# A change to a kernel

A Trainium2 kernel in Tile. Each change is traced through the code before it is run; then its result is given, and at the end why.

## The inputs

From the reference program:

~~~python
kernel_name = 'mk_gnn_resnorm_d2_gnn_r8_4a3870'
~~~

The reference program's inputs, by name, type and shape:

~~~text
x: float32 [12500, 64]
src: int32 [200000]
dst: int32 [200000]
edge_attr_32: float32 [200000, 32]
edge_type_8: int32 [200000]
L0_gnn_u: float32 [16, 32]
L0_gnn_W1: float32 [192, 64]
L0_gnn_b1: float32 [64]
L0_gnn_W2: float32 [160, 64]
L0_gnn_b2: float32 [64]
L1_gnn_fc_weight: float32 [8, 64, 64]
L1_gnn_attn_weight: float32 [8, 128, 1]
~~~

## The kernel

This version passes the check below.

~~~python
from contextlib import ExitStack
import concourse.bass as bass
import concourse.tile as tile
from concourse import mybir
from concourse._compat import with_exitstack
from concourse.bass import ds
from concourse.masks import make_identity
F32 = mybir.dt.float32
BF16 = mybir.dt.bfloat16
I32 = mybir.dt.int32
AF = mybir.ActivationFunctionType
OP = mybir.AluOpType
AX = mybir.AxisListType
ENG = mybir.EngineType
PSUM = bass.MemoryType.PSUM
N, E, D, DE, NR = 12500, 200000, 64, 32, 8
P = 125
NT = N // P
KS = 4
RE = KS * P
S = 2
K = S * KS
NC = E // P
NRUN = E // RE
NG = NRUN // S
RQ = 4
W = 96
NWIN = (N + W - 1) // W
LATE = 1
NS = NG + LATE
NQ1 = 4
Q = 3 * NR + 1
C = D + 1
EPS = 1e-5
@with_exitstack
def gnn_kernel(ctx: ExitStack, tc, x, xT, src, dstp, dst, et, eaT, u, W1, b1, W2, b2, fc, aw, out):
    nc = tc.nc
    consts = ctx.enter_context(tc.tile_pool(name="consts", bufs=1))
    keep = ctx.enter_context(tc.tile_pool(name="keep", bufs=1))
    dram = ctx.enter_context(tc.tile_pool(name="dram", bufs=1, space=bass.MemoryType.DRAM))
    fixed = ctx.enter_context(tc.tile_pool(name="fixed", bufs=1, space=PSUM))
    a_tab = dram.tile([N + W, D], F32, name="a_tab")
    b_tab = dram.tile([N, D], F32, name="b_tab")
    z_tab = dram.tile([N * NR, D + 1], F32, name="z_tab")
    d_tab = dram.tile([N + W, Q], BF16, name="d_tab")
    x1_tab = dram.tile([N, D], F32, name="x1_tab")
    bases = dram.tile([3, NRUN], F32, name="bases")
    rel_tab = dram.tile([NRUN, RE], BF16, name="rel_tab")
    ident = consts.tile([128, 128], F32, name="ident")
    make_identity(nc, ident)
    none = consts.tile([P, 1], F32, name="none")
    nc.vector.memset(none, 0.0)
    eps = consts.tile([P, 1], F32, name="eps")
    nc.vector.memset(eps, EPS)
    iota = consts.tile([128, 128], F32, name="iota")
    nc.gpsimd.iota(iota, pattern=[[1, 128]], base=0, channel_multiplier=0,
                   allow_small_or_imprecise_dtypes=True)
    iota_p = consts.tile([128, 1], F32, name="iota_p")
    nc.gpsimd.iota(iota_p, pattern=[[0, 1]], base=0, channel_multiplier=1,
                   allow_small_or_imprecise_dtypes=True)
    minus_p = consts.tile([128, 1], F32, name="minus_p")
    nc.vector.tensor_scalar_mul(minus_p, iota_p, -1.0)
    steps = consts.tile([P, NWIN], F32, name="steps")
    nc.gpsimd.iota(steps, pattern=[[W, NWIN]], base=0, channel_multiplier=0,
                   allow_small_or_imprecise_dtypes=True)
    firsts = consts.tile([P, NT], F32, name="firsts")
    nc.gpsimd.iota(firsts, pattern=[[P, NT]], base=0, channel_multiplier=0,
                   allow_small_or_imprecise_dtypes=True)
    paces = consts.tile([1, NS], F32, name="paces")
    nc.gpsimd.iota(paces, pattern=[[P, NS]], base=0, channel_multiplier=0,
                   allow_small_or_imprecise_dtypes=True)
    ones_row = consts.tile([1, W], BF16, name="ones_row")
    nc.vector.memset(ones_row, 1.0)
    psc = fixed.tile([128, 512], F32, name="psc")
    nc.vector.tensor_copy(psc[:, :128], iota)
    iota_n, iota_r = psc[:P, :W], psc[:P, :NR]
    w1x = consts.tile([D, 2, D], F32, name="w1x")
    nc.sync.dma_start(w1x, W1[0:2 * D, :].rearrange("(s i) o -> i s o", s=2))
    w1u = consts.tile([DE, D], F32, name="w1u")
    nc.sync.dma_start(w1u, W1[2 * D + DE:, :])
    w2x = consts.tile([2 * D, D], F32, name="w2x")
    nc.sync.dma_start(w2x, W2[0:2 * D, :])
    w2u = consts.tile([DE, D], F32, name="w2u")
    nc.sync.dma_start(w2u, W2[2 * D:, :])
    u0 = consts.tile([DE, 1], F32, name="u0")
    nc.sync.dma_start(u0, u[0:1, :].rearrange("o c -> c o"))
    c1 = consts.tile([P, D], F32, name="c1")
    nc.sync.dma_start(c1, b1.partition_broadcast(P))
    c2 = consts.tile([P, D], F32, name="c2")
    nc.sync.dma_start(c2, b2.partition_broadcast(P))
    fcw = consts.tile([D, NR, D], F32, name="fcw")
    nc.scalar.dma_start(fcw, fc.rearrange("r i o -> i r o"))
    wsd = consts.tile([D, 2, NR], F32, name="wsd")
    src_i = keep.tile([P, NC], I32, name="src_i")
    nc.scalar.dma_start(src_i, src)
    et_i = keep.tile([P, NC], I32, name="et_i")
    nc.scalar.dma_start(et_i, et)
    dst_i = keep.tile([P, NC], I32, name="dst_i")
    nc.scalar.dma_start(dst_i, dstp)
    rel = keep.tile([P, NC], F32, name="rel")
    base_b = keep.tile([P, NRUN], F32, name="base_b")
    row_i = keep.tile([P, NC], I32, name="row_i")
    nc.vector.scalar_tensor_tensor(row_i, src_i, float(NR), et_i, OP.mult, OP.add)
    base_row = keep.tile([1, NRUN], I32, name="base_row")
    count_row = keep.tile([1, NRUN], I32, name="count_row")
    runs_more = keep.tile([1, 1], I32, name="runs_more")
    slot_row = keep.tile([1, NS + 1], I32, name="slot_row")
    dqs = []
    for j in range(2):
        t = keep.tile([P, Q], BF16, name=f"dq{j}")
        nc.vector.memset(t[:, 3 * NR:], 1.0)
        dqs.append(t)
    nodes = ctx.enter_context(ExitStack())
    npool = nodes.enter_context(tc.tile_pool(name="nodes", bufs=1))
    xa = npool.tile([2 * D, N + W], F32, name="xa")
    nc.gpsimd.memset(xa[D:, :], 0.0)
    for j in range(4):
        s = slice(j * (N // 4), (j + 1) * (N // 4))
        nc.sync.dma_start(xa[:D, s], xT[:, s])
    aws = []
    for j in range(4):
        t = npool.tile([128, S, D], F32, name=f"aw{j}")
        for s in range(S):
            nc.scalar.dma_start(t[W:, s, :], W1[2 * D:2 * D + DE, :])
        aws.append(t)
    with (
        tc.tile_pool(name="pre", bufs=1) as pre,
        tc.tile_pool(name="pre2", bufs=2) as pre2,
        tc.tile_pool(name="pre_ps", bufs=2, space=PSUM) as pps,
    ):
        for c, wu in ((c1, w1u), (c2, w2u)):
            ps = pps.tile([P, 4, 2 * D], F32, tag="ab", name="ps_c")
            nc.tensor.matmul(ps[:, 0, :D], u0.to_broadcast([DE, P]), wu, start=True, stop=True)
            nc.vector.tensor_add(c, c, ps[:, 0, :D])
        for j in range(NT // 4):
            ps = pps.tile([P, 4, 2 * D], F32, tag="ab", name="ps_ab")
            for i in range(4):
                t = j * 4 + i
                nc.tensor.matmul(ps[:, i, :], xa[:D, t * P:(t + 1) * P], w1x, start=True, stop=True)
            a_s = pre2.tile([P, 4, D], F32, name="a_s", bufs=4)
            b_s = pre2.tile([P, 4, D], F32, name="b_s", bufs=4)
            nc.scalar.copy(b_s, ps[:, :, D:])
            nc.vector.tensor_add(a_s, ps[:, :, :D], c1[:, None, :].to_broadcast([P, 4, D]))
            rows = slice(j * 4 * P, (j + 1) * 4 * P)
            nc.sync.dma_start(b_tab[rows, :].rearrange("(i p) d -> p i d", p=P), b_s)
            nc.scalar.dma_start(a_tab[rows, :].rearrange("(i p) d -> p i d", p=P), a_s)
        zero = pre.tile([W, D], F32, name="zero")
        nc.vector.memset(zero, 0.0)
        nc.scalar.dma_start(a_tab[N:, :], zero)
        zero_q = pre.tile([W, Q], BF16, name="zero_q")
        nc.vector.memset(zero_q, 0.0)
        nc.scalar.dma_start(d_tab[N:, :], zero_q)
        NQ = NRUN // RQ
        dg = pre.tile([NQ, RQ, RE], I32, name="dg")
        nc.sync.dma_start(dg, dst.rearrange("(q r) e -> q r e", r=RQ))
        low = pre.tile([NQ, RQ], F32, name="low")
        nc.vector.tensor_reduce(low, dg, AX.X, OP.min)
        nc.sync.dma_start(bases[0].rearrange("(q r) -> q r", r=RQ), low)
        dr = pre.tile([NQ, RQ, RE], BF16, name="dr")
        nc.vector.tensor_sub(dr, dg, low.unsqueeze(2).to_broadcast([NQ, RQ, RE]))
        nc.sync.dma_start(rel_tab.rearrange("(q r) e -> q r e", r=RQ), dr)
        high = pre.tile([NQ, RQ], F32, name="high")
        nc.vector.tensor_reduce(high, dg, AX.X, OP.max)
        nc.vector.tensor_sub(high, high, low)
        past = pre.tile([NQ, RQ, NWIN], F32, name="past")
        nc.vector.tensor_tensor(past, steps[:NQ, None, :].to_broadcast([NQ, RQ, NWIN]),
                                high.unsqueeze(2).to_broadcast([NQ, RQ, NWIN]), OP.is_le)
        count = pre.tile([NQ, RQ], F32, name="count")
        nc.vector.tensor_reduce(count, past, AX.X, OP.add)
        nc.sync.dma_start(bases[1].rearrange("(q r) -> q r", r=RQ), count)
        begun = pre.tile([NQ, RQ, NT], F32, name="begun")
        nc.vector.tensor_tensor(begun, firsts[:NQ, None, :].to_broadcast([NQ, RQ, NT]),
                                low.unsqueeze(2).to_broadcast([NQ, RQ, NT]), OP.is_le)
        at = pre.tile([NQ, RQ], F32, name="at")
        nc.vector.tensor_reduce(at, begun, AX.X, OP.add)
        nc.vector.tensor_scalar(at, at, -1.0, float(P), OP.add, OP.mult)
        nc.sync.dma_start(bases[2].rearrange("(q r) -> q r", r=RQ), at)
        both = pre.tile([1, 3, NRUN], F32, name="both")
        nc.sync.dma_start(both, bases.rearrange("(o s) r -> o s r", o=1))
        nc.vector.tensor_copy(base_row, both[:, 0, :])
        nc.vector.tensor_copy(count_row, both[:, 1, :])
        more = pre.tile([1, 1], F32, name="more")
        nc.vector.tensor_reduce(more, both[:, 1, :], AX.X, OP.max)
        one = pre.tile([1, 1], F32, name="one")
        nc.vector.tensor_scalar(one, more, 1.5, None, OP.is_lt)
        nc.vector.tensor_scalar(more, more, 1.5, float(NRUN), OP.is_ge, OP.mult)
        nc.vector.tensor_copy(runs_more, more)
        lo = [pre.tile([1, 2 * NS], F32, name=f"lo{i}") for i in range(2)]
        for t in lo:
            nc.vector.memset(t, float(N))
        nc.vector.tensor_reduce(lo[0][:, :NG - 1], both[:, 2, S:].rearrange("o (g s) -> o g s", s=S), AX.X, OP.min)
        step = 1
        while step < NS:
            nc.vector.tensor_tensor(lo[1][:, :NS], lo[0][:, :NS], lo[0][:, step:step + NS], OP.min)
            lo.reverse()
            step *= 2
        up = [pre.tile([1, 2 * NS], F32, name=f"up{i}") for i in range(2)]
        for t in up:
            nc.vector.memset(t, float(P))
        nc.vector.scalar_tensor_tensor(up[0][:, NS:], lo[0][:, :NS], one, paces, OP.mult, OP.subtract)
        step = 1
        while step < NS:
            nc.vector.tensor_tensor(up[1][:, NS:], up[0][:, NS:], up[0][:, NS - step:2 * NS - step], OP.min)
            up.reverse()
            step *= 2
        done = pre.tile([1, NS], F32, name="done")
        nc.vector.scalar_tensor_tensor(done, up[0][:, NS:], float(P), paces, OP.min, OP.add)
        nc.vector.tensor_copy(slot_row[:, NS:], done[:, NS - 1:])
        nc.vector.tensor_scalar(slot_row[:, :NS], done, -float(P), 0.0, OP.add, OP.max)
        nc.sync.dma_start(base_b, bases[0].partition_broadcast(P))
        nc.vector.tensor_sub(
            rel.rearrange("p (r k) -> p r k", k=KS), dst_i.rearrange("p (r k) -> p r k", k=KS),
            base_b.unsqueeze(2).to_broadcast([P, NRUN, KS]))
        for s in range(2):
            awb = pre2.tile([D, NR, D], F32, name="awb")
            nc.scalar.dma_start(awb, aw[:, s * D:(s + 1) * D].partition_broadcast(D))
            nc.vector.tensor_mul(awb, awb, fcw)
            nc.vector.tensor_reduce(wsd[:, s, :], awb, AX.X, OP.add)
    def window_of(row, at, *engines):
        return nc.values_load(row[0:1, at], engines=engines, min_val=0, max_val=N - 1,
                              skip_runtime_bounds_check_because="a destination, so a node")
    def each_window(body):
        last = nc.values_load(runs_more[0:1, 0:1], min_val=0, max_val=NRUN)
        with tc.For_i(0, last) as r:
            n = nc.values_load(count_row[0:1, ds(r, 1)], min_val=1, max_val=NWIN)
            with tc.For_i(1, n) as w:
                body(r, w)
    def spread(psum, row, n):
        ps = psum.tile([W, n, 512], F32, name="ps_row")
        for s in range(n):
            nc.tensor.matmul(ps[:, s, :RE], ones_row, row[:, s, :], start=True, stop=True)
        return ps[:, :, :RE]
    def choose(work, rel_of, n):
        oh = work.tile([P, n * KS, W], F32, name="oh")
        nc.vector.tensor_tensor(oh, iota_n[:, None, :].to_broadcast([P, n * KS, W]),
                                rel_of.unsqueeze(2).to_broadcast([P, n * KS, W]), OP.is_equal)
        return oh
    def further(work, r, w):
        chunks = ds(r * KS, KS)
        idx = work.tile([P, KS], I32, name="x_idx")
        nc.vector.tensor_copy(idx, src_i[:, chunks])
        rl = work.tile([P, KS], F32, name="x_rel")
        nc.vector.tensor_scalar(rl, dst_i[:, chunks], base_b[:, ds(r, 1)], None, OP.subtract)
        nc.vector.tensor_scalar(rl, rl, steps[:, ds(w, 1)], None, OP.subtract)
        row_i = work.tile([1, RE], I32, name="x_row_i")
        nc.sync.dma_start(row_i, dst[ds(r, 1), :])
        nc.vector.tensor_scalar(row_i, row_i, base_b[0:1, ds(r, 1)], None, OP.subtract)
        row = work.tile([1, 1, RE], BF16, name="x_row")
        nc.vector.tensor_scalar(row[:, 0, :], row_i, steps[0:1, ds(w, 1)], None, OP.subtract)
        base = nc.s_assert_within(
            window_of(base_row, ds(r, 1), ENG.DVE, ENG.SP) + w * W, 0, N - 1,
            skip_runtime_bounds_check_because="the window holds a destination of the run")
        return idx, rl, row, base
    def sum0(work, psum, n, idx, rel_of, row_of, ea_of, wins_of, aw_t):
        row = row_of()
        cb = work.tile([128, n, RE], F32, name="cb", bufs=4)
        nc.sync.dma_start(cb[W:, :, :], ea_of.rearrange("r c e -> c r e"))
        for s, b in enumerate(wins_of(ENG.SP)):
            nc.sync.dma_start(aw_t[:W, s, :], a_tab[ds(b, W), :])
        bg = work.tile([P, n * KS, D], F32, name="bg", bufs=4)
        for k in range(n * KS):
            nc.gpsimd.indirect_dma_start(
                out=bg[:, k, :], out_offset=None, in_=b_tab[:, :],
                in_offset=bass.IndirectOffsetOnAxis(ap=idx[:, k:k + 1], axis=0))
        yield
        ps_row = spread(psum, row, n)
        yield
        nc.vector.tensor_scalar(cb[:W, :, :], ps_row, iota_p[:W], None, OP.is_equal)
        yield
        pm = psum.tile([P, n * KS, D], F32, name="pm")
        for k in range(n * KS):
            s, i = divmod(k, KS)
            nc.tensor.matmul(pm[:, k, :], cb[:, s, i * P:(i + 1) * P], aw_t[:, s, :], start=True, stop=True)
        oh = choose(work, rel_of, n)
        yield
        msg = work.tile([P, n * KS, D], F32, name="msg")
        nc.vector.tensor_add(msg, pm, bg)
        nc.scalar.activation(msg, msg, AF.Relu)
        yield
        pa = psum.tile([128, n, W], F32, name="pa")
        for k in range(n * KS):
            s, i = divmod(k, KS)
            nc.tensor.matmul(pa[D:, s, :], msg[:, k, :], oh[:, k, :], start=(i == 0), stop=(i == KS - 1))
        yield
        wins = wins_of(ENG.DVE)
        yield
        for s, b in enumerate(wins):
            mine = xa[D:, ds(b, W)]
            nc.vector.tensor_add(mine, mine, pa[D:, s, :])
    def parts(work, v, to, shape):
        rest = work.tile(shape, F32, name="rest")
        nc.vector.tensor_copy(to(0), v)
        nc.vector.tensor_sub(rest, v, to(0))
        nc.vector.tensor_copy(to(1), rest)
        nc.vector.tensor_sub(to(2), rest, to(1))
    def finish0(work, psum, n0_of, dq):
        n0 = n0_of(ENG.DVE)
        yield
        xs = work.tile([2 * D, P], F32, name="xs")
        nc.vector.tensor_copy(xs, xa[:, ds(n0, P)])
        n0 = n0_of(ENG.SP)
        xn = work.tile([P, D], F32, name="xn")
        nc.sync.dma_start(xn, x[ds(n0, P), :])
        yield
        po = psum.tile([P, D], F32, name="po")
        nc.tensor.matmul(po, xs, w2x, start=True, stop=True)
        yield
        y = work.tile([P, D], F32, name="y")
        nc.vector.tensor_add(y, po, c2)
        nc.vector.scalar_tensor_tensor(y, y, 0.0, xn, OP.max, OP.add)
        st = work.tile([P, nc.vector.BN_STATS_DIM], F32, name="ln_st")
        nc.vector.bn_stats(out=st, in_=y)
        mv = work.tile([P, nc.vector.BN_AGGR_DIM], F32, name="ln_mv")
        nc.vector.bn_aggr(out=mv, in_=st)
        v = work.tile([P, 1], F32, name="ln_v1")
        nc.scalar.activation(v, mv[:, 1:2], AF.Sqrt, bias=eps)
        yield
        nc.vector.reciprocal(v, v)
        x1 = work.tile([P, D], F32, name="x1")
        nc.vector.tensor_scalar(x1, y, mv[:, 0:1], v, OP.subtract, OP.mult)
        nc.sync.dma_start(x1_tab[ds(n0, P), :], x1)
        yield
        px = psum.tile([D, P], F32, name="px")
        nc.tensor.transpose(px, x1, ident[:P, :P])
        yield
        x1T = work.tile([D, P], F32, name="x1T")
        nc.vector.tensor_copy(x1T, px)
        yield
        pz = psum.tile([P, NR, D], F32, name="pz")
        nc.tensor.matmul(pz, x1T, fcw, start=True, stop=True)
        yield
        pw = psum.tile([P, D], F32, name="pw")
        nc.tensor.matmul(pw[:, :2 * NR], x1T, wsd.rearrange("d s r -> d (s r)"), start=True, stop=True)
        yield
        z = work.tile([P, NR, D + 1], F32, name="z")
        nc.scalar.copy(z[:, :, :D], pz)
        nc.vector.tensor_copy(z[:, :, D], pw[:, :NR])
        nc.sync.dma_start(
            z_tab[ds(n0 * NR, P * NR), :].rearrange("(p r) c -> p (r c)", r=NR),
            z.rearrange("p r c -> p (r c)"))
        parts(work, pw[:, NR:2 * NR], lambda i: dq[:, i * NR:(i + 1) * NR], [P, NR])
        nc.sync.dma_start(d_tab[ds(n0, P), :], dq)
    def slot(i):
        return lambda engine: nc.values_load(
            slot_row[0:1, i:i + 1], engines=[engine], min_val=0, max_val=N - P,
            skip_runtime_bounds_check_because="the first node of a tile")
    def row_load(work, g):
        def load():
            row = work.tile([1, S, RE], BF16, name="row", bufs=4)
            nc.sync.dma_start(row, rel_tab[g * S:(g + 1) * S, :].rearrange("(o s) e -> o s e", o=1))
            return row
        return load
    def wins_load(g):
        return lambda engine: [window_of(base_row, slice(g * S + s, g * S + s + 1), engine) for s in range(S)]
    def all_of(pieces):
        for _ in pieces:
            pass
    class Banks:
        def __init__(self, pool, tags={}, **bufs):
            self.pool, self.tags, self.bufs = pool, tags, bufs
        def tile(self, shape, dt, name):
            return self.pool.tile(shape, dt, name=name, tag=self.tags.get(name, name), bufs=self.bufs.get(name, 1))
    groups, slots = {}, {}
    def group(g):
        if 0 <= g < NG:
            next(groups[g], None)
    def node(i):
        if 0 <= i < NS:
            next(slots[i], None)
    with (
        tc.tile_pool(name="l0", bufs=2) as work,
        tc.tile_pool(name="l0_ps", bufs=1, space=PSUM) as pool,
        tc.manual_schedule(),
    ):
        psum = Banks(pool, {"po": "small", "pw": "small"})
        for i in range(-3, NS + 2):
            g = i + 3
            if g < NG:
                c = slice(g * K, (g + 1) * K)
                groups[g] = sum0(work, psum, S, src_i[:, c], rel[:, c], row_load(work, g),
                                 eaT[g * S:(g + 1) * S], wins_load(g), aws[g % 4])
            if 0 <= i < NS:
                slots[i] = finish0(work, psum, slot(i), dqs[i % 2])
            group(i + 3)
            node(i - 2)
            group(i)
            node(i - 1)
            node(i - 2)
            group(i)
            group(i + 2)
            group(i)
            node(i)
            node(i - 1)
            node(i - 2)
            node(i - 1)
            group(i)
            node(i)
            node(i - 1)
            group(i + 3)
            group(i + 1)
            node(i)
    with (
        tc.tile_pool(name="r0", bufs=1) as work,
        tc.tile_pool(name="r0_ps", bufs=1, space=PSUM) as psum,
    ):
        def more0(r, w):
            idx, rl, row, base = further(work, r, w)
            all_of(sum0(work, psum, 1, idx, rl, lambda: row, eaT[ds(r, 1)], lambda engine: [base], aws[0]))
        each_window(more0)
    with (
        tc.tile_pool(name="r0n", bufs=1) as work,
        tc.tile_pool(name="r0n_ps", bufs=1, space=PSUM) as psum,
    ):
        begin = nc.values_load(slot_row[0:1, NS:], min_val=0, max_val=N)
        with tc.For_i(begin, N, P) as n0:
            at = nc.s_assert_within(n0, 0, N - P, skip_runtime_bounds_check_because="the first node of a tile")
            all_of(finish0(work, psum, lambda engine: at, dqs[0]))
    nodes.close()
    late = ctx.enter_context(tc.tile_pool(name="late", bufs=1))
    acc = late.tile([C, N + W], F32, name="acc")
    top = late.tile([C, N + W], F32, name="top")
    for t in (acc, top):
        nc.scalar.copy(t, none[:D + 1].to_broadcast([C, N + W]))
    def sum1(work, psum, n, idx, rel_of, et_of, row_of, wins_of):
        row = row_of()
        dw = work.tile([W, n, Q], BF16, name="dw", bufs=4)
        for s, b in enumerate(wins_of(ENG.SP)):
            nc.sync.dma_start(dw[:, s, :], d_tab[ds(b, W), :])
        zg = work.tile([P, n * KS, C], F32, name="zg", bufs=4)
        for k in range(n * KS):
            nc.gpsimd.indirect_dma_start(
                out=zg[:, k, :], out_offset=None, in_=z_tab[:, :],
                in_offset=bass.IndirectOffsetOnAxis(ap=idx[:, k:k + 1], axis=0))
        yield
        off = work.tile([W, n, RE], BF16, name="off")
        for s in range(n):
            ps_row = psum.tile([W, 512], F32, name="ps_row")
            nc.tensor.matmul(ps_row[:, :RE], ones_row, row[:, s, :], start=True, stop=True)
            nc.scalar.activation(off[:, s, :], ps_row[:, :RE], AF.Abs, bias=minus_p[:W])
            yield
        ohT = work.tile([W, n, RE], BF16, name="ohT", bufs=3)
        nc.scalar.activation(ohT, off, AF.Relu, bias=1.0, scale=-1.0)
        yield
        oh = choose(work, rel_of, n)
        yield
        pq = psum.tile([P, n * KS, Q + 4], F32, name="pq")
        for k in range(n * KS):
            s, i = divmod(k, KS)
            nc.tensor.matmul(pq[:, k, :Q], ohT[:, s, i * P:(i + 1) * P], dw[:, s, :], start=True, stop=True)
        yield
        er = work.tile([P, n * KS, NR], F32, name="er")
        nc.vector.tensor_tensor(er, iota_r[:, None, :].to_broadcast([P, n * KS, NR]),
                                et_of.unsqueeze(2).to_broadcast([P, n * KS, NR]), OP.is_equal)
        ed = work.tile([P, n * KS, 3, NR], F32, name="ed")
        nc.vector.tensor_tensor(ed, pq[:, :, :3 * NR].rearrange("p k (j r) -> p k j r", j=3),
                                er.unsqueeze(2).to_broadcast([P, n * KS, 3, NR]), OP.mult)
        e = work.tile([P, n * KS], F32, name="e")
        nc.vector.tensor_reduce(e, ed.rearrange("p k j r -> p k (j r)"), AX.X, OP.add)
        yield
        nc.vector.tensor_add(e, e, zg[:, :, D])
        nc.vector.scalar_tensor_tensor(e, e, 0.0, pq[:, :, 3 * NR], OP.max, OP.mult)
        pt = psum.tile([128, n * (W + P)], F32, name="pt")
        tp = pt[:P, :n * W].rearrange("p (s w) -> p s w", s=n)
        tt = pt[:W, n * W:].rearrange("p (s e) -> p s e", s=n)
        t = work.tile([P, n, W], F32, name="t")
        for i in range(KS):
            for s in range(n):
                k = s * KS + i
                to = t if i == KS - 1 else tp
                if i == 0:
                    nc.vector.tensor_scalar(to[:, s, :], oh[:, k, :], e[:, k:k + 1], None, OP.mult)
                else:
                    nc.vector.scalar_tensor_tensor(to[:, s, :], oh[:, k, :], e[:, k:k + 1], tp[:, s, :],
                                                   OP.mult, OP.max)
        for s in range(n):
            nc.tensor.transpose(tt[:, s, :], t[:, s, :], ident[:P, :P])
        yield
        m = work.tile([W, n], F32, name="m")
        nc.vector.tensor_reduce(m, tt, AX.X, OP.max)
        mq = work.tile([W, n, 3], BF16, name="mq")
        parts(work, m, lambda i: mq[:, :, i], [W, n])
        yield
        for k in range(n * KS):
            s, i = divmod(k, KS)
            nc.tensor.matmul(pq[:, k, Q:Q + 3], ohT[:, s, i * P:(i + 1) * P], mq[:, s, :], start=True, stop=True)
        yield
        em = work.tile([P, n * KS], F32, name="em")
        nc.vector.tensor_reduce(em, pq[:, :, Q:Q + 3], AX.X, OP.add)
        nc.vector.tensor_sub(e, e, em)
        wz = work.tile([P, n * KS, C], F32, name="wz")
        nc.scalar.activation(pq[:, :, Q + 3], e, AF.Exp)
        nc.scalar.activation(wz[:, :, D], e, AF.Exp)
        yield
        nc.vector.tensor_mul(wz[:, :, :D], zg[:, :, :D], pq[:, :, Q + 3:].to_broadcast([P, n * KS, D]))
        yield
        pb = psum.tile([C, n, 512], F32, name="pb")[:, :, :4 * W].rearrange("c s (j w) -> c s j w", j=4)
        ph = pb[:, :, 3, :]
        for s in range(n):
            nc.tensor.matmul(pb[:, s, 0, :], m[:, s:s + 1].to_broadcast([W, C]), ident[:W, :W],
                             start=True, stop=True)
        for k in range(n * KS):
            s, i = divmod(k, KS)
            nc.tensor.matmul(ph[:, s, :], wz[:, k, :], oh[:, k, :], start=(i == 0), stop=(i == KS - 1))
        yield
        wins = wins_of(ENG.DVE)
        yield
        d = work.tile([C, n, W], F32, name="d")
        for s, b in enumerate(wins):
            most = top[:, ds(b, W)]
            nc.vector.tensor_sub(d[:, s, :], most, pb[:, s, 0, :])
            nc.vector.tensor_max(most, most, pb[:, s, 0, :])
        r = work.tile([C, 2, n, W], F32, name="r")
        fe = work.tile([C, n, W], F32, name="fe")
        nc.scalar.activation(r[:, 0, :, :], d, AF.Relu)
        nc.scalar.activation(fe, r[:, 0, :, :], AF.Exp, scale=-1.0)
        nc.scalar.activation(r[:, 1, :, :], d, AF.Relu, scale=-1.0)
        nc.scalar.activation(pb[:, :, 1, :], r[:, 1, :, :], AF.Exp, scale=-1.0)
        yield
        for s, b in enumerate(wins):
            mine = acc[:, ds(b, W)]
            nc.vector.tensor_mul(pb[:, s, 2, :], ph[:, s, :], fe[:, s, :])
            nc.vector.tensor_mul(mine, mine, pb[:, s, 1, :])
            nc.vector.tensor_add(mine, mine, pb[:, s, 2, :])
    def finish1(work, psum, n0_of, y, mv):
        n0 = n0_of(ENG.DVE)
        yield
        own = work.tile([C, P], F32, name="own")
        nc.vector.tensor_copy(own, acc[:, ds(n0, P)])
        n0 = n0_of(ENG.SP)
        xn = work.tile([P, D], F32, name="xn1")
        nc.sync.dma_start(xn, x1_tab[ds(n0, P), :])
        yield
        pl = psum.tile([P, C], F32, name="pl")
        nc.tensor.transpose(pl, own, ident[:C, :C])
        yield
        den = work.tile([P, 1], F32, name="den")
        nc.vector.tensor_scalar_max(den, pl[:, D:], 1e-30)
        nc.vector.reciprocal(den, den)
        nc.vector.scalar_tensor_tensor(y, pl[:, :D], den, xn, OP.mult, OP.add)
        st = work.tile([P, nc.vector.BN_STATS_DIM], F32, name="ln_st")
        nc.vector.bn_stats(out=st, in_=y)
        nc.vector.bn_aggr(out=mv, in_=st)
    def scale1(work, n0s_of, y, mv):
        n = len(n0s_of)
        v = work.tile([P, n], F32, name="ln_v")
        nc.scalar.activation(v, mv[:, :n, 1], AF.Sqrt, bias=eps)
        again = work.tile([1, 1], F32, name="again")
        nc.scalar.activation(again, none[:1], AF.Exp)
        nc.vector.reciprocal(v, v)
        for j, n0_of in enumerate(n0s_of):
            nc.vector.tensor_scalar(y[:, j, :], y[:, j, :], mv[:, j, 0:1], v[:, j:j + 1], OP.subtract, OP.mult)
            nc.sync.dma_start(out[ds(n0_of(ENG.SP), P), :], y[:, j, :])
    with (
        tc.tile_pool(name="l1", bufs=2) as work,
        tc.tile_pool(name="l1_ps", bufs=1, space=PSUM) as pool,
        tc.manual_schedule(),
    ):
        psum = Banks(pool, pq=2)
        groups, slots, ys = {}, {}, {}
        for i in range(-3, NS + 2):
            g = i + 3
            if g < NG:
                c = slice(g * K, (g + 1) * K)
                groups[g] = sum1(work, psum, S, row_i[:, c], rel[:, c], et_i[:, c], row_load(work, g), wins_load(g))
            j = i - 1
            if 0 <= j < NS:
                if j % NQ1 == 0:
                    ys[j // NQ1] = (work.tile([P, NQ1, D], F32, name="y1"),
                                    work.tile([P, NQ1, nc.vector.BN_AGGR_DIM], F32, name="ln_mv"))
                y, mv = ys[j // NQ1]
                slots[j] = finish1(work, psum, slot(j), y[:, j % NQ1, :], mv[:, j % NQ1, :])
            group(i + 3)
            group(i + 2)
            group(i)
            group(i + 2)
            group(i + 2)
            group(i + 1)
            group(i - 1)
            node(i - 1)
            group(i)
            group(i)
            group(i + 1)
            group(i - 1)
            group(i)
            node(i - 2)
            group(i - 1)
            node(i - 1)
            group(i)
            group(i)
            group(i + 1)
            node(i - 1)
            j = i - 2
            if 0 <= j < NS and (j % NQ1 == NQ1 - 1 or j == NS - 1):
                scale1(work, [slot(q) for q in range(j - j % NQ1, j + 1)], *ys[j // NQ1])
    with (
        tc.tile_pool(name="r1", bufs=1) as work,
        tc.tile_pool(name="r1_ps", bufs=1, space=PSUM) as psum,
    ):
        def more1(r, w):
            idx, rl, row, base = further(work, r, w)
            chunks = ds(r * KS, KS)
            etx = work.tile([P, KS], I32, name="x_et")
            nc.vector.tensor_copy(etx, et_i[:, chunks])
            nc.vector.tensor_copy(idx, row_i[:, chunks])
            all_of(sum1(work, psum, 1, idx, rl, etx, lambda: row, lambda engine: [base]))
        each_window(more1)
    with (
        tc.tile_pool(name="r1n", bufs=1) as work,
        tc.tile_pool(name="r1n_ps", bufs=1, space=PSUM) as psum,
    ):
        begin = nc.values_load(slot_row[0:1, NS:], min_val=0, max_val=N)
        with tc.For_i(begin, N, P) as n0:
            at = nc.s_assert_within(n0, 0, N - P, skip_runtime_bounds_check_because="the first node of a tile")
            y = work.tile([P, 1, D], F32, name="y1")
            mv = work.tile([P, 1, nc.vector.BN_AGGR_DIM], F32, name="ln_mv")
            all_of(finish1(work, psum, lambda engine: at, y[:, 0, :], mv[:, 0, :]))
            scale1(work, [lambda engine: at], y, mv)
def kernel(x, src, dst, edge_attr_32, edge_type_8, L0_gnn_u, L0_gnn_W1, L0_gnn_b1, L0_gnn_W2,
           L0_gnn_b2, L1_gnn_fc_weight, L1_gnn_attn_weight):
    import numpy as np
    import concourse.bacc as bacc
    from concourse.bass_utils import run_bass_kernel_spmd
    x, src, dst, ea, et = (np.asarray(a) for a in (x, src, dst, edge_attr_32, edge_type_8))
    by_chunk = [a.reshape(NC, P).T for a in (src, dst, et)]
    given = {
        "x": x,
        "xT": x.T,
        "src": by_chunk[0],
        "dstp": by_chunk[1],
        "dst": dst.reshape(NRUN, RE),
        "et": by_chunk[2],
        "eaT": ea.reshape(NRUN, RE, DE).transpose(0, 2, 1),
        "u": L0_gnn_u,
        "W1": L0_gnn_W1,
        "b1": L0_gnn_b1,
        "W2": L0_gnn_W2,
        "b2": L0_gnn_b2,
        "fc": L1_gnn_fc_weight,
        "aw": np.asarray(L1_gnn_attn_weight)[:, :, 0],
    }
    nc = bacc.Bacc("TRN2", target_bir_lowering=False, num_devices=1)
    arrays, args = {}, []
    for name, a in given.items():
        a = np.ascontiguousarray(a)
        arrays[f"in_{name}"] = a
        args.append(nc.dram_tensor(f"in_{name}", a.shape, mybir.dt.from_np(a.dtype), kind="ExternalInput").ap())
    args.append(nc.dram_tensor("out", (N, D), F32, kind="ExternalOutput").ap())
    with tile.TileContext(nc) as tc:
        gnn_kernel(tc, *args)
    r = run_bass_kernel_spmd(nc, [arrays], core_ids=[0])
    return r.results[0]["out"]
~~~

## The check

Each version is built for the chip and then run in the instruction-level simulator with its race detector on. The run must end, and the outputs must be finite and agree with the reference within bounds. A version can fail by a data race, a semaphore race, a deadlock, NaN or inf, wrong values, a read of memory that it has not written, or a refusal by the build. The simulator fills memory that was never written with NaN and refuses most reads of bytes that still belong to an earlier tile. Tile gives a tile its slot at its first write; tiles of one tag take their slots in the order in which the code first writes them, while other ready work may be reordered; a deadlock over slots is found when the kernel is built. The race detector takes semaphore waits and drains, with what follows from them, as order. Queue order serves between TensorE's matmuls and transposes, except in the row-tile case below; on another engine it does not order a compute instruction's write after an earlier compute instruction's read, whatever the distance. It also counts as data races, when nothing orders them, two engines on one PSUM bank and 32-partition quadrant, reads included; two matmuls from different row tiles of one tiling mode into one bank and quadrant; and two Pool instructions in which different Q7 cores both read or both write the same 16 partitions, the cores being counted from each operand's start partition. A wait on an engine's compute instruction covers its earlier compute instructions. Most reads of SBUF or PSUM bytes last written under another tensor's name are refused, padding included.

## Change 1, to the kernel above

~~~diff
--- before.py
+++ after.py
@@ -15,15 +15,18 @@
 PSUM = bass.MemoryType.PSUM
 N, E, D, DE, NR = 12500, 200000, 64, 32, 8
 P = 125
+EC = 128
 NT = N // P
 KS = 4
-RE = KS * P
+RE = KS * EC
 S = 2
 K = S * KS
-NC = E // P
-NRUN = E // RE
-NG = NRUN // S
 RQ = 4
+NCE = -(-E // EC)
+NRE = -(-NCE // KS)
+NRUN = -(-NRE // RQ) * RQ
+NC = NRUN * KS
+NG = -(-NRE // S)
 W = 96
 NWIN = (N + W - 1) // W
 LATE = 1
@@ -60,7 +63,7 @@
                    allow_small_or_imprecise_dtypes=True)
     minus_p = consts.tile([128, 1], F32, name="minus_p")
     nc.vector.tensor_scalar_mul(minus_p, iota_p, -1.0)
-    steps = consts.tile([P, NWIN], F32, name="steps")
+    steps = consts.tile([128, NWIN], F32, name="steps")
     nc.gpsimd.iota(steps, pattern=[[W, NWIN]], base=0, channel_multiplier=0,
                    allow_small_or_imprecise_dtypes=True)
     firsts = consts.tile([P, NT], F32, name="firsts")
@@ -73,7 +76,7 @@
     nc.vector.memset(ones_row, 1.0)
     psc = fixed.tile([128, 512], F32, name="psc")
     nc.vector.tensor_copy(psc[:, :128], iota)
-    iota_n, iota_r = psc[:P, :W], psc[:P, :NR]
+    iota_n, iota_r = psc[:EC, :W], psc[:EC, :NR]
     w1x = consts.tile([D, 2, D], F32, name="w1x")
     nc.sync.dma_start(w1x, W1[0:2 * D, :].rearrange("(s i) o -> i s o", s=2))
     w1u = consts.tile([DE, D], F32, name="w1u")
@@ -91,15 +94,15 @@
     fcw = consts.tile([D, NR, D], F32, name="fcw")
     nc.scalar.dma_start(fcw, fc.rearrange("r i o -> i r o"))
     wsd = consts.tile([D, 2, NR], F32, name="wsd")
-    src_i = keep.tile([P, NC], I32, name="src_i")
+    src_i = keep.tile([EC, NC], I32, name="src_i")
     nc.scalar.dma_start(src_i, src)
-    et_i = keep.tile([P, NC], I32, name="et_i")
+    et_i = keep.tile([EC, NC], I32, name="et_i")
     nc.scalar.dma_start(et_i, et)
-    dst_i = keep.tile([P, NC], I32, name="dst_i")
+    dst_i = keep.tile([EC, NC], I32, name="dst_i")
     nc.scalar.dma_start(dst_i, dstp)
-    rel = keep.tile([P, NC], F32, name="rel")
-    base_b = keep.tile([P, NRUN], F32, name="base_b")
-    row_i = keep.tile([P, NC], I32, name="row_i")
+    rel = keep.tile([EC, NC], F32, name="rel")
+    base_b = keep.tile([EC, NRUN], F32, name="base_b")
+    row_i = keep.tile([EC, NC], I32, name="row_i")
     nc.vector.scalar_tensor_tensor(row_i, src_i, float(NR), et_i, OP.mult, OP.add)
     base_row = keep.tile([1, NRUN], I32, name="base_row")
     count_row = keep.tile([1, NRUN], I32, name="count_row")
@@ -207,10 +210,10 @@
         nc.vector.scalar_tensor_tensor(done, up[0][:, NS:], float(P), paces, OP.min, OP.add)
         nc.vector.tensor_copy(slot_row[:, NS:], done[:, NS - 1:])
         nc.vector.tensor_scalar(slot_row[:, :NS], done, -float(P), 0.0, OP.add, OP.max)
-        nc.sync.dma_start(base_b, bases[0].partition_broadcast(P))
+        nc.sync.dma_start(base_b, bases[0].partition_broadcast(EC))
         nc.vector.tensor_sub(
             rel.rearrange("p (r k) -> p r k", k=KS), dst_i.rearrange("p (r k) -> p r k", k=KS),
-            base_b.unsqueeze(2).to_broadcast([P, NRUN, KS]))
+            base_b.unsqueeze(2).to_broadcast([EC, NRUN, KS]))
         for s in range(2):
             awb = pre2.tile([D, NR, D], F32, name="awb")
             nc.scalar.dma_start(awb, aw[:, s * D:(s + 1) * D].partition_broadcast(D))
@@ -231,15 +234,22 @@
             nc.tensor.matmul(ps[:, s, :RE], ones_row, row[:, s, :], start=True, stop=True)
         return ps[:, :, :RE]
     def choose(work, rel_of, n):
-        oh = work.tile([P, n * KS, W], F32, name="oh")
-        nc.vector.tensor_tensor(oh, iota_n[:, None, :].to_broadcast([P, n * KS, W]),
-                                rel_of.unsqueeze(2).to_broadcast([P, n * KS, W]), OP.is_equal)
+        oh = work.tile([EC, n * KS, W], F32, name="oh")
+        nc.vector.tensor_tensor(oh, iota_n[:, None, :].to_broadcast([EC, n * KS, W]),
+                                rel_of.unsqueeze(2).to_broadcast([EC, n * KS, W]), OP.is_equal)
         return oh
+    def gather(to, table, idx, chunks):
+        for k in range(chunks):
+            nc.gpsimd.indirect_dma_start(
+                out=to[:, k, :], out_offset=None, in_=table[:, :],
+                in_offset=bass.IndirectOffsetOnAxis(ap=idx[:, k:k + 1], axis=0))
+        if chunks < to.shape[1]:
+            nc.gpsimd.memset(to[:, chunks:, :], 0.0)
     def further(work, r, w):
         chunks = ds(r * KS, KS)
-        idx = work.tile([P, KS], I32, name="x_idx")
+        idx = work.tile([EC, KS], I32, name="x_idx")
         nc.vector.tensor_copy(idx, src_i[:, chunks])
-        rl = work.tile([P, KS], F32, name="x_rel")
+        rl = work.tile([EC, KS], F32, name="x_rel")
         nc.vector.tensor_scalar(rl, dst_i[:, chunks], base_b[:, ds(r, 1)], None, OP.subtract)
         nc.vector.tensor_scalar(rl, rl, steps[:, ds(w, 1)], None, OP.subtract)
         row_i = work.tile([1, RE], I32, name="x_row_i")
@@ -251,29 +261,26 @@
             window_of(base_row, ds(r, 1), ENG.DVE, ENG.SP) + w * W, 0, N - 1,
             skip_runtime_bounds_check_because="the window holds a destination of the run")
         return idx, rl, row, base
-    def sum0(work, psum, n, idx, rel_of, row_of, ea_of, wins_of, aw_t):
+    def sum0(work, psum, n, chunks, idx, rel_of, row_of, ea_of, wins_of, aw_t):
         row = row_of()
         cb = work.tile([128, n, RE], F32, name="cb", bufs=4)
         nc.sync.dma_start(cb[W:, :, :], ea_of.rearrange("r c e -> c r e"))
         for s, b in enumerate(wins_of(ENG.SP)):
             nc.sync.dma_start(aw_t[:W, s, :], a_tab[ds(b, W), :])
-        bg = work.tile([P, n * KS, D], F32, name="bg", bufs=4)
-        for k in range(n * KS):
-            nc.gpsimd.indirect_dma_start(
-                out=bg[:, k, :], out_offset=None, in_=b_tab[:, :],
-                in_offset=bass.IndirectOffsetOnAxis(ap=idx[:, k:k + 1], axis=0))
+        bg = work.tile([EC, n * KS, D], F32, name="bg", bufs=4)
+        gather(bg, b_tab, idx, chunks)
         yield
         ps_row = spread(psum, row, n)
         yield
         nc.vector.tensor_scalar(cb[:W, :, :], ps_row, iota_p[:W], None, OP.is_equal)
         yield
-        pm = psum.tile([P, n * KS, D], F32, name="pm")
+        pm = psum.tile([EC, n * KS, D], F32, name="pm")
         for k in range(n * KS):
             s, i = divmod(k, KS)
-            nc.tensor.matmul(pm[:, k, :], cb[:, s, i * P:(i + 1) * P], aw_t[:, s, :], start=True, stop=True)
+            nc.tensor.matmul(pm[:, k, :], cb[:, s, i * EC:(i + 1) * EC], aw_t[:, s, :], start=True, stop=True)
         oh = choose(work, rel_of, n)
         yield
-        msg = work.tile([P, n * KS, D], F32, name="msg")
+        msg = work.tile([EC, n * KS, D], F32, name="msg")
         nc.vector.tensor_add(msg, pm, bg)
         nc.scalar.activation(msg, msg, AF.Relu)
         yield
@@ -344,14 +351,18 @@
         return lambda engine: nc.values_load(
             slot_row[0:1, i:i + 1], engines=[engine], min_val=0, max_val=N - P,
             skip_runtime_bounds_check_because="the first node of a tile")
+    def span(g):
+        n = min(S, NRE - g * S)
+        return n, min(n * KS, NCE - g * K), slice(g * K, g * K + n * KS)
     def row_load(work, g):
         def load():
-            row = work.tile([1, S, RE], BF16, name="row", bufs=4)
-            nc.sync.dma_start(row, rel_tab[g * S:(g + 1) * S, :].rearrange("(o s) e -> o s e", o=1))
+            n = span(g)[0]
+            row = work.tile([1, n, RE], BF16, name="row", bufs=4)
+            nc.sync.dma_start(row, rel_tab[g * S:g * S + n, :].rearrange("(o s) e -> o s e", o=1))
             return row
         return load
     def wins_load(g):
-        return lambda engine: [window_of(base_row, slice(g * S + s, g * S + s + 1), engine) for s in range(S)]
+        return lambda engine: [window_of(base_row, slice(g * S + s, g * S + s + 1), engine) for s in range(span(g)[0])]
     def all_of(pieces):
         for _ in pieces:
             pass
@@ -376,9 +387,9 @@
         for i in range(-3, NS + 2):
             g = i + 3
             if g < NG:
-                c = slice(g * K, (g + 1) * K)
-                groups[g] = sum0(work, psum, S, src_i[:, c], rel[:, c], row_load(work, g),
-                                 eaT[g * S:(g + 1) * S], wins_load(g), aws[g % 4])
+                n, chunks, c = span(g)
+                groups[g] = sum0(work, psum, n, chunks, src_i[:, c], rel[:, c], row_load(work, g),
+                                 eaT[g * S:g * S + n], wins_load(g), aws[g % 4])
             if 0 <= i < NS:
                 slots[i] = finish0(work, psum, slot(i), dqs[i % 2])
             group(i + 3)
@@ -405,7 +416,7 @@
     ):
         def more0(r, w):
             idx, rl, row, base = further(work, r, w)
-            all_of(sum0(work, psum, 1, idx, rl, lambda: row, eaT[ds(r, 1)], lambda engine: [base], aws[0]))
+            all_of(sum0(work, psum, 1, KS, idx, rl, lambda: row, eaT[ds(r, 1)], lambda engine: [base], aws[0]))
         each_window(more0)
     with (
         tc.tile_pool(name="r0n", bufs=1) as work,
@@ -421,16 +432,13 @@
     top = late.tile([C, N + W], F32, name="top")
     for t in (acc, top):
         nc.scalar.copy(t, none[:D + 1].to_broadcast([C, N + W]))
-    def sum1(work, psum, n, idx, rel_of, et_of, row_of, wins_of):
+    def sum1(work, psum, n, chunks, idx, rel_of, et_of, row_of, wins_of):
         row = row_of()
         dw = work.tile([W, n, Q], BF16, name="dw", bufs=4)
         for s, b in enumerate(wins_of(ENG.SP)):
             nc.sync.dma_start(dw[:, s, :], d_tab[ds(b, W), :])
-        zg = work.tile([P, n * KS, C], F32, name="zg", bufs=4)
-        for k in range(n * KS):
-            nc.gpsimd.indirect_dma_start(
-                out=zg[:, k, :], out_offset=None, in_=z_tab[:, :],
-                in_offset=bass.IndirectOffsetOnAxis(ap=idx[:, k:k + 1], axis=0))
+        zg = work.tile([EC, n * KS, C], F32, name="zg", bufs=4)
+        gather(zg, z_tab, idx, chunks)
         yield
         off = work.tile([W, n, RE], BF16, name="off")
         for s in range(n):
@@ -443,26 +451,26 @@
         yield
         oh = choose(work, rel_of, n)
         yield
-        pq = psum.tile([P, n * KS, Q + 4], F32, name="pq")
+        pq = psum.tile([EC, n * KS, Q + 4], F32, name="pq")
         for k in range(n * KS):
             s, i = divmod(k, KS)
-            nc.tensor.matmul(pq[:, k, :Q], ohT[:, s, i * P:(i + 1) * P], dw[:, s, :], start=True, stop=True)
-        yield
-        er = work.tile([P, n * KS, NR], F32, name="er")
-        nc.vector.tensor_tensor(er, iota_r[:, None, :].to_broadcast([P, n * KS, NR]),
-                                et_of.unsqueeze(2).to_broadcast([P, n * KS, NR]), OP.is_equal)
-        ed = work.tile([P, n * KS, 3, NR], F32, name="ed")
+            nc.tensor.matmul(pq[:, k, :Q], ohT[:, s, i * EC:(i + 1) * EC], dw[:, s, :], start=True, stop=True)
+        yield
+        er = work.tile([EC, n * KS, NR], F32, name="er")
+        nc.vector.tensor_tensor(er, iota_r[:, None, :].to_broadcast([EC, n * KS, NR]),
+                                et_of.unsqueeze(2).to_broadcast([EC, n * KS, NR]), OP.is_equal)
+        ed = work.tile([EC, n * KS, 3, NR], F32, name="ed")
         nc.vector.tensor_tensor(ed, pq[:, :, :3 * NR].rearrange("p k (j r) -> p k j r", j=3),
-                                er.unsqueeze(2).to_broadcast([P, n * KS, 3, NR]), OP.mult)
-        e = work.tile([P, n * KS], F32, name="e")
+                                er.unsqueeze(2).to_broadcast([EC, n * KS, 3, NR]), OP.mult)
+        e = work.tile([EC, n * KS], F32, name="e")
         nc.vector.tensor_reduce(e, ed.rearrange("p k j r -> p k (j r)"), AX.X, OP.add)
         yield
         nc.vector.tensor_add(e, e, zg[:, :, D])
         nc.vector.scalar_tensor_tensor(e, e, 0.0, pq[:, :, 3 * NR], OP.max, OP.mult)
-        pt = psum.tile([128, n * (W + P)], F32, name="pt")
-        tp = pt[:P, :n * W].rearrange("p (s w) -> p s w", s=n)
+        pt = psum.tile([128, n * (W + EC)], F32, name="pt")
+        tp = pt[:EC, :n * W].rearrange("p (s w) -> p s w", s=n)
         tt = pt[:W, n * W:].rearrange("p (s e) -> p s e", s=n)
-        t = work.tile([P, n, W], F32, name="t")
+        t = work.tile([EC, n, W], F32, name="t")
         for i in range(KS):
             for s in range(n):
                 k = s * KS + i
@@ -473,7 +481,7 @@
                     nc.vector.scalar_tensor_tensor(to[:, s, :], oh[:, k, :], e[:, k:k + 1], tp[:, s, :],
                                                    OP.mult, OP.max)
         for s in range(n):
-            nc.tensor.transpose(tt[:, s, :], t[:, s, :], ident[:P, :P])
+            nc.tensor.transpose(tt[:, s, :], t[:, s, :], ident[:EC, :EC])
         yield
         m = work.tile([W, n], F32, name="m")
         nc.vector.tensor_reduce(m, tt, AX.X, OP.max)
@@ -482,16 +490,16 @@
         yield
         for k in range(n * KS):
             s, i = divmod(k, KS)
-            nc.tensor.matmul(pq[:, k, Q:Q + 3], ohT[:, s, i * P:(i + 1) * P], mq[:, s, :], start=True, stop=True)
-        yield
-        em = work.tile([P, n * KS], F32, name="em")
+            nc.tensor.matmul(pq[:, k, Q:Q + 3], ohT[:, s, i * EC:(i + 1) * EC], mq[:, s, :], start=True, stop=True)
+        yield
+        em = work.tile([EC, n * KS], F32, name="em")
         nc.vector.tensor_reduce(em, pq[:, :, Q:Q + 3], AX.X, OP.add)
         nc.vector.tensor_sub(e, e, em)
-        wz = work.tile([P, n * KS, C], F32, name="wz")
+        wz = work.tile([EC, n * KS, C], F32, name="wz")
         nc.scalar.activation(pq[:, :, Q + 3], e, AF.Exp)
         nc.scalar.activation(wz[:, :, D], e, AF.Exp)
         yield
-        nc.vector.tensor_mul(wz[:, :, :D], zg[:, :, :D], pq[:, :, Q + 3:].to_broadcast([P, n * KS, D]))
+        nc.vector.tensor_mul(wz[:, :, :D], zg[:, :, :D], pq[:, :, Q + 3:].to_broadcast([EC, n * KS, D]))
         yield
         pb = psum.tile([C, n, 512], F32, name="pb")[:, :, :4 * W].rearrange("c s (j w) -> c s j w", j=4)
         ph = pb[:, :, 3, :]
@@ -560,8 +568,9 @@
         for i in range(-3, NS + 2):
             g = i + 3
             if g < NG:
-                c = slice(g * K, (g + 1) * K)
-                groups[g] = sum1(work, psum, S, row_i[:, c], rel[:, c], et_i[:, c], row_load(work, g), wins_load(g))
+                n, chunks, c = span(g)
+                groups[g] = sum1(work, psum, n, chunks, row_i[:, c], rel[:, c], et_i[:, c],
+                                 row_load(work, g), wins_load(g))
             j = i - 1
             if 0 <= j < NS:
                 if j % NQ1 == 0:
@@ -599,10 +608,10 @@
         def more1(r, w):
             idx, rl, row, base = further(work, r, w)
             chunks = ds(r * KS, KS)
-            etx = work.tile([P, KS], I32, name="x_et")
+            etx = work.tile([EC, KS], I32, name="x_et")
             nc.vector.tensor_copy(etx, et_i[:, chunks])
             nc.vector.tensor_copy(idx, row_i[:, chunks])
-            all_of(sum1(work, psum, 1, idx, rl, etx, lambda: row, lambda engine: [base]))
+            all_of(sum1(work, psum, 1, KS, idx, rl, etx, lambda: row, lambda engine: [base]))
         each_window(more1)
     with (
         tc.tile_pool(name="r1n", bufs=1) as work,
@@ -621,15 +630,19 @@
     import concourse.bacc as bacc
     from concourse.bass_utils import run_bass_kernel_spmd
     x, src, dst, ea, et = (np.asarray(a) for a in (x, src, dst, edge_attr_32, edge_type_8))
-    by_chunk = [a.reshape(NC, P).T for a in (src, dst, et)]
+    more = NC * EC - E
+    srcp, etp, dstp, dstr = (np.pad(a, (0, more), mode="edge") for a in (src, et, dst, dst))
+    dstp[E:] = 1 << 20
+    by_chunk = [a.reshape(NC, EC).T for a in (srcp, dstp, etp)]
+    eap = np.pad(ea, ((0, more), (0, 0)))
     given = {
         "x": x,
         "xT": x.T,
         "src": by_chunk[0],
         "dstp": by_chunk[1],
-        "dst": dst.reshape(NRUN, RE),
+        "dst": dstr.reshape(NRUN, RE),
         "et": by_chunk[2],
-        "eaT": ea.reshape(NRUN, RE, DE).transpose(0, 2, 1),
+        "eaT": eap.reshape(NRUN, RE, DE).transpose(0, 2, 1),
         "u": L0_gnn_u,
         "W1": L0_gnn_W1,
         "b1": L0_gnn_b1,
~~~

### Trace

1. The diff in order.
 - Constants: chunks go from P=125 to EC=128 edges, so RE=512. NCE=ceil(200000/128)=1563, NRE=391, NRUN=392, NC=1568, NG=196, K=8, NS=197.
 - `steps` gets 128 partitions. `iota_n` and `iota_r` read `psc[:EC]`.
 - `src_i`, `et_i`, `dst_i`, `rel`, `base_b`, `row_i` get 128 partitions.
 - `base_b` load, `choose`, `further`: P becomes EC.
 - `gather` is new: it loads `chunks` chunks and memsets the rest on Pool.
 - `sum0` and `sum1` take `chunks`. Tiles `bg`, `pm`, `msg`, `zg`, `pq`, `er`, `ed`, `e`, `t`, `wz`, `pt` use EC.
 - `span(g)` gives n, chunks and columns. `row_load` and `wins_load` follow it. The rest loops pass KS.
 - Host: edges are padded, `dstp[E:] = 1 << 20`, `dstr` is edge padded, `eap` is zero padded.

2. Shapes in the preamble. NQ=392//4=98 partitions, so `steps[:NQ]` and `firsts[:NQ]` fit. `lo[0][:, :NG - 1]` has 195 columns, and `both[:, 2, S:]` has 390 values, or 195 pairs. They match. `dg` rearranges 392 rows into 98×4.

3. PSUM, layer 0. `psc` takes 1 bank; `ps_row` [96,2,512] takes 2, with each matmul writing 512 fp32 into exactly one bank. `pm` is 8*64*4=2048 B, one bank. `pa`, `small`, `px`, `pz` take one each. The sum is 8 banks. Layer 1: `psc` 1, `ps_row` 1, `pq` 8*29*4=928 B twice for 2, `pt` 2*(96+128)*4=1792 B for 1, `pb` 2, `pl` 1. Also 8.

4. SBUF. The five index tiles shrink from 6400 to 6272 B per partition each. `cb` grows from 4000 to 4096 B, four times, and `off` and `ohT` by 48 B each. Growth is small.

5. Padding values. Does a padded edge contribute? In chunk 1562, lanes 64..127 have `dst_i`=1048576, exact in fp32, so `rel` is far above 95 and `oh` is zero there. `rel_tab` uses the edge value, so those lanes still select a finite row. `msg` and `wz` stay finite and are multiplied by zero in the sums. `src` padding repeats a valid node, so the gather index is in bounds. Padding adds nothing.

6. The last group. g=195: n=min(2, 391-390)=1, chunks=min(4, 1563-1560)=3, columns 1560..1563. `gather` fills k=0,1,2 and memsets `to[:, 3:, :]`, so every read of `bg` and `zg` is written under its own name. Groups 0..194 have n=2 and chunks=8, with no memset.

7. Does n=1 alter the hand-made pipeline? `sum0` has no yield inside a loop over n, so its pieces keep their places in layer 0. `sum1` does have one:
 `for s in range(n): ... nc.scalar.activation(off[:, s, :], ...)` followed by `yield` inside the loop.
 With n=2 the pieces are 1 load, 2 s=0, 3 s=1, 4 `ohT`, 5 `oh`, 6 `pq`, 7 `er`/`ed`/`e`, 8 `pt`, 9 `m`, 10 second `pq`, 11 `em`, 12 multiply, 13 `pb`/`ph`, 14 wins, 15 `d`, 16 final. With n=1 piece 3 vanishes, and everything later comes one call earlier.

8. Calls of one layer 1 iteration, in order: group(i+3), (i+2), (i), (i+2), (i+2), (i+1), (i-1), node, (i), (i), (i+1), (i-1), (i), node, (i-1), node, (i), (i), (i+1), node. Per group this gives 1+3+3+6+3=16 calls, which fits 16 pieces. In a middle trip, say i=100: group 102 runs pieces 2,3,4; group 101 runs 5,6,7, with `oh`101 at its first call; group 100 runs 8..13, with its last `oh` read in 13. `oh`101 takes the slot of `oh`99, whose last reader ran in iteration 99. With bufs=2 that works.

9. Iteration i=193. Group 195 got its load at i=192. Its three group(i+2) calls now run s=0, `ohT`, and then `oh = choose(...)`. The next call in the code is group(i+1), group 194, n=2, which runs its own piece 5: `oh = choose(...)`. So `oh`195 is written first, directly before `oh`194.

10. Slots of tag `oh`. `choose` calls `work.tile(..., name="oh")` without bufs, and the pool is `tc.tile_pool(name="l1", bufs=2)`. At the start of i=193, `oh`193 holds one slot, written at i=192. `oh`192 was last read by the `ph` matmuls of group 192 at the end of i=192, so its slot is free and `oh`195 takes it. `oh`194 then needs a slot. `oh`193 is still needed by
 `nc.tensor.matmul(ph[:, s, :], wz[:, k, :], oh[:, k, :], ...)` of group 193, its sixth group(i) call, later in iteration 193. `oh`195 is needed by group 195's `ph` even later.

11. Can that wait end? `oh`194 is a Vector instruction waiting for group 193's `ph` matmuls. Those read `wz`, made by `nc.vector.tensor_mul(wz...)` in piece 12, after Vector's `m`, `parts` and `em` of pieces 9 and 11. All are coded after `oh`194 on the Vector queue, which the Trainium skill describes as strict FIFO. The block is under `tc.manual_schedule()`, so the hand-written order is the queue order, and Vector stands in front of the work that would free the slot. If instead ready work were reordered past it, `oh`194 could be delayed and the loop could finish; the name of the block and its hand-interleaved pieces speak against that.

12. Other tags under the shift. `pq`195 is written at group(i+1)'s first call in i=194; `pq`193 was last read at i=193 (piece 12), so it is free. `pt`195 comes at the last group(i+1) call of i=194, after group 194 read its `pt` in `m`. `ohT` has three buffers. `e`195 comes after `em` of group 193. `oh` is the only one that over-subscribes.

13. Remaining places. `pt` with n=1 is 224 columns in the same tag, smaller than the slot. The rest loops pass n=1 through `all_of`, one group at a time in bufs=1 pools, with no interleaving.

14. Weighing. Shapes, banks, padding and the short gather hold. The missing yield of group 195 makes three `oh` tiles live in two slots, a certain circular wait in the coded order. The forecast is a slot deadlock in layer 1, found when the kernel is built.

Verdict before the run: it deadlocks (chance of passing: 6 in 100).

### Result

The version deadlocked.

~~~text
DeadlockException: Deadlock detected!
Tile oh_53991 (needed by I-53992, InstTensorTensor from kernel.py::238) is waiting for a slot of tag 'oh' (without tag= or offset=, a tile's tag is its name) of pool 'l1' (bufs=2); all of that tag's slots are held by oh_53874, oh_53989.
If the tiles on a line above must be live at the same time, raise bufs= for their tag or give some of them another tag.
  line 661, in kernel: with tile.TileContext(nc) as tc:
~~~

## Trying a fix

Steps 9 to 11 found this fault: the message's waiting `oh_53991` is likely group 194's tile, and its holders `oh_53874` and `oh_53989` are likely those of groups 193 and 195. A repair can give `sum1` with n=1 back its missing piece, which needs no third buffer.

~~~diff
--- before.py
+++ after.py
@@ -447,4 +447,6 @@
             nc.scalar.activation(off[:, s, :], ps_row[:, :RE], AF.Abs, bias=minus_p[:W])
             yield
+        for _ in range(S - n):
+            yield
         ohT = work.tile([W, n, RE], BF16, name="ohT", bufs=3)
         nc.scalar.activation(ohT, off, AF.Relu, bias=1.0, scale=-1.0)
~~~

Group 195 again has 16 pieces for 16 calls, so its `choose` runs at the first group(i+1) call of i=194, after group 193 has finished with `oh`. The added piece is empty, and `all_of` in the rest loops just passes over it. No tile or byte is added. The remaining risk is a fault that the deadlock hid, such as one in the Pool memset of the short gather or in the padded lanes; the traced shapes and values speak against that. Chance of passing: 91 in 100.

The patched version passed the check.

The pass shows that the build now finds slots for every tile and that the padded lanes and the Pool memset hold in the check; the version was not run on a chip. It does not confirm which group each tile id of the message belongs to, which stays likely. The patch cures the fault and gives up no part of the change. A third buffer for `oh` in `choose` is another place, untested here.

## Why change 1 failed

The deciding rule comes from the check's terms: tiles of one tag are first written in coded order, and each takes its slot at its first write. A tile written early therefore holds its slot against the next one, whose wait cannot end where the work that would free a slot is held behind it; work that is only coded later may still run first if it is ready and may be reordered. In the kernel before change 1 every pipelined group passed n=S, so the number of pieces never varied.

On a chip. The build stops while the instructions are being ordered, so no program exists and nothing reaches a chip.

The trace in hindsight. Steps 7, 9 and 10 decided it and hold: the lost piece, the early `choose` at i=193, and three live `oh` tiles for two slots.

Step 11 rested partly on a guess, that the name `manual_schedule` means the coded order is kept; the result settles that Tile did not escape the wait by reordering. The message confirms the tag, the pool and the two buffers. It does not test step 12's clearance of the other tags under the shift, and neither does the patched version, since it restores the old piece positions.

To carry over. When a change gives a hand-interleaved generator a shorter last group, count its yields for that group. If a `yield` sits in a loop over the group's size, rerun the last iterations and count the live tiles of each tag against its `bufs`.
